# Moving the per-head D skip product of the paired groups from the vector engine to the scalar engine, with its semaphore waits

A Trainium2 kernel in raw Bass, reviewed for correctness before it was run.

## The reference

~~~python
import numpy as np
import jax
import jax.numpy as jnp
def _softmax(x, axis=-1):
    return jax.nn.softmax(x, axis=axis)
def _gelu(x):
    return jax.nn.gelu(x, approximate=True)
def _silu(x):
    return jax.nn.silu(x)
def _sigmoid(x):
    return jax.nn.sigmoid(x)
def _layernorm(x, axis=-1, eps=1e-05):
    m = jnp.mean(x, axis=axis, keepdims=True)
    v = jnp.var(x, axis=axis, keepdims=True)
    return (x - m) / jnp.sqrt(v + eps)
def _scatter_add(tgt, idx, src, axis=0):
    return tgt.at[idx].add(src)
def _segment_sum(src, seg, n):
    return jax.ops.segment_sum(src, seg, n)
kernel_name = 'mk_prb_d1_jaxref_r4_1b7da6'
def setup_inputs(seed: int=0):
    np.random.seed(seed)
    _w = jnp.asarray
    def _L0_attn_setup():
        import jax, jax.numpy as jnp
        import numpy as np
        from jax import lax
        H = 64
        P = 64
        N = 128
        G = 8
        K = 4
        D_MODEL = 1024
        I = H * P
        GN = G * N
        CONV_DIM = I + 2 * GN
        PROJ = I + CONV_DIM + H
        EPS = 1e-05
        GROUP_SIZE = I // G
        def _reference_tuple_inner(hidden_states, in_proj_w, conv_weight, conv_bias, dt_bias, A_log, D, norm_weight, out_proj_w):
            B, L, _ = hidden_states.shape
            proj = jnp.einsum('bld,pd->blp', hidden_states, in_proj_w)
            gate = proj[..., :I]
            hbc = proj[..., I:I + CONV_DIM]
            dt = proj[..., -H:]
            pad = jnp.pad(hbc, ((0, 0), (K - 1, 0), (0, 0)))
            conv = conv_bias
            for k in range(K):
                conv = conv + pad[:, k:k + L, :] * conv_weight[:, k]
            xBC = jax.nn.silu(conv)
            x = xBC[..., :I].reshape(B, L, H, P)
            Bm = xBC[..., I:I + GN].reshape(B, L, G, N)
            Cm = xBC[..., I + GN:].reshape(B, L, G, N)
            hpg = H // G
            B_h = jnp.repeat(Bm, hpg, axis=2)
            C_h = jnp.repeat(Cm, hpg, axis=2)
            dt_p = jax.nn.softplus(dt + dt_bias)
            A = -jnp.exp(A_log)
            dA = jnp.exp(dt_p * A)
            dtx = dt_p[..., None] * x
            def step(state, inp):
                dA_t, dtx_t, B_t, C_t = inp
                state = state * dA_t[..., None, None] + dtx_t[..., None] * B_t[:, :, None, :]
                y_t = jnp.einsum('bhpn,bhn->bhp', state, C_t)
                return (state, y_t)
            xs = (jnp.moveaxis(dA, 1, 0), jnp.moveaxis(dtx, 1, 0), jnp.moveaxis(B_h, 1, 0), jnp.moveaxis(C_h, 1, 0))
            state0 = jnp.zeros((B, H, P, N), jnp.float32)
            final_state, ys = lax.scan(step, state0, xs)
            y = jnp.moveaxis(ys, 0, 1) + x * D[None, None, :, None]
            y = y.reshape(B, L, I)
            yg = y.reshape(B, L, G, GROUP_SIZE)
            var = jnp.mean(yg * yg, axis=-1, keepdims=True)
            yn = (yg * lax.rsqrt(var + EPS)).reshape(B, L, I) * norm_weight
            yn = yn * jax.nn.silu(gate)
            out = jnp.einsum('bli,di->bld', yn, out_proj_w)
            conv_state_new = jnp.moveaxis(hbc[:, L - (K - 1):, :], 1, 2)
            return (out, conv_state_new, final_state)
        key = jax.random.key(seed)
        ks = jax.random.split(key, 6)
        B, L = (2, 512)
        s = 0.02
        return {'hidden_states': jax.random.normal(ks[0], (B, L, D_MODEL), jnp.float32), 'in_proj_w': jax.random.normal(ks[1], (PROJ, D_MODEL), jnp.float32) * s, 'conv_weight': jax.random.normal(ks[2], (CONV_DIM, K), jnp.float32) * s, 'conv_bias': jnp.zeros((CONV_DIM,), jnp.float32), 'dt_bias': jnp.ones((H,), jnp.float32), 'A_log': jnp.log(jnp.arange(1, H + 1, dtype=jnp.float32)), 'D': jnp.ones((H,), jnp.float32), 'norm_weight': jnp.ones((I,), jnp.float32), 'out_proj_w': jax.random.normal(ks[3], (D_MODEL, I), jnp.float32) * s}
    _L0_attn_in = _L0_attn_setup()
    def _L0_ffn_setup():
        import jax, jax.numpy as jnp
        import numpy as np
        NUM_EXPERTS = 8
        TOP_K = 2
        RANK = 16
        LORA_ALPHA = 32
        SCALING = LORA_ALPHA / RANK
        key = jax.random.key(seed)
        ks = jax.random.split(key, 6)
        B, S, D_IN, D_OUT = (4, 512, 1024, 1024)
        x = jax.random.normal(ks[0], (B, S, D_IN), dtype=jnp.float32)
        W_base = jax.random.normal(ks[1], (D_OUT, D_IN), dtype=jnp.float32) * 0.02
        b_base = jax.random.normal(ks[2], (D_OUT,), dtype=jnp.float32) * 0.02
        W_router = jax.random.normal(ks[3], (NUM_EXPERTS, D_IN), dtype=jnp.float32) * 0.02
        A = jax.random.normal(ks[4], (NUM_EXPERTS, RANK, D_IN), dtype=jnp.float32) * 0.02
        Bm = jax.random.normal(ks[5], (D_OUT, RANK), dtype=jnp.float32) * 0.02
        Bm = jnp.broadcast_to(Bm, (NUM_EXPERTS, D_OUT, RANK)) * jnp.arange(1, NUM_EXPERTS + 1, dtype=jnp.float32)[:, None, None] * 0.2
        return {'x': x, 'W_base': W_base, 'b_base': b_base, 'W_router': W_router, 'A': A, 'B': Bm}
    _L0_ffn_in = _L0_ffn_setup()
    _d = {'L0_attn_hidden_states': _L0_attn_in['hidden_states'], 'L0_attn_in_proj_w': _L0_attn_in['in_proj_w'], 'L0_attn_conv_weight': _L0_attn_in['conv_weight'], 'L0_attn_conv_bias': _L0_attn_in['conv_bias'], 'L0_attn_dt_bias': _L0_attn_in['dt_bias'], 'L0_attn_A_log': _L0_attn_in['A_log'], 'L0_attn_D': _L0_attn_in['D'], 'L0_attn_norm_weight': _L0_attn_in['norm_weight'], 'L0_attn_out_proj_w': _L0_attn_in['out_proj_w'], 'L0_ffn_W_base': _L0_ffn_in['W_base'], 'L0_ffn_b_base': _L0_ffn_in['b_base'], 'L0_ffn_W_router': _L0_ffn_in['W_router'], 'L0_ffn_A': _L0_ffn_in['A'], 'L0_ffn_B': _L0_ffn_in['B']}
    _x0 = _d['L0_attn_hidden_states']
    _d['L0_attn_hidden_states'] = jax.random.normal(jax.random.fold_in(jax.random.key(seed), 1), (1, 2048, 1024), dtype=_x0.dtype)
    del _x0
    return _d
def reference(L0_attn_hidden_states, L0_attn_in_proj_w, L0_attn_conv_weight, L0_attn_conv_bias, L0_attn_dt_bias, L0_attn_A_log, L0_attn_D, L0_attn_norm_weight, L0_attn_out_proj_w, L0_ffn_W_base, L0_ffn_b_base, L0_ffn_W_router, L0_ffn_A, L0_ffn_B):
    def _L0_attn_ref(hidden_states, in_proj_w, conv_weight, conv_bias, dt_bias, A_log, D, norm_weight, out_proj_w):
        import jax, jax.numpy as jnp
        import numpy as np
        from jax import lax
        H = 64
        P = 64
        N = 128
        G = 8
        K = 4
        D_MODEL = 1024
        I = H * P
        GN = G * N
        CONV_DIM = I + 2 * GN
        PROJ = I + CONV_DIM + H
        EPS = 1e-05
        GROUP_SIZE = I // G
        def _reference_tuple_inner(hidden_states, in_proj_w, conv_weight, conv_bias, dt_bias, A_log, D, norm_weight, out_proj_w):
            B, L, _ = hidden_states.shape
            proj = jnp.einsum('bld,pd->blp', hidden_states, in_proj_w)
            gate = proj[..., :I]
            hbc = proj[..., I:I + CONV_DIM]
            dt = proj[..., -H:]
            pad = jnp.pad(hbc, ((0, 0), (K - 1, 0), (0, 0)))
            conv = conv_bias
            for k in range(K):
                conv = conv + pad[:, k:k + L, :] * conv_weight[:, k]
            xBC = jax.nn.silu(conv)
            x = xBC[..., :I].reshape(B, L, H, P)
            Bm = xBC[..., I:I + GN].reshape(B, L, G, N)
            Cm = xBC[..., I + GN:].reshape(B, L, G, N)
            hpg = H // G
            B_h = jnp.repeat(Bm, hpg, axis=2)
            C_h = jnp.repeat(Cm, hpg, axis=2)
            dt_p = jax.nn.softplus(dt + dt_bias)
            A = -jnp.exp(A_log)
            dA = jnp.exp(dt_p * A)
            dtx = dt_p[..., None] * x
            def step(state, inp):
                dA_t, dtx_t, B_t, C_t = inp
                state = state * dA_t[..., None, None] + dtx_t[..., None] * B_t[:, :, None, :]
                y_t = jnp.einsum('bhpn,bhn->bhp', state, C_t)
                return (state, y_t)
            xs = (jnp.moveaxis(dA, 1, 0), jnp.moveaxis(dtx, 1, 0), jnp.moveaxis(B_h, 1, 0), jnp.moveaxis(C_h, 1, 0))
            state0 = jnp.zeros((B, H, P, N), jnp.float32)
            final_state, ys = lax.scan(step, state0, xs)
            y = jnp.moveaxis(ys, 0, 1) + x * D[None, None, :, None]
            y = y.reshape(B, L, I)
            yg = y.reshape(B, L, G, GROUP_SIZE)
            var = jnp.mean(yg * yg, axis=-1, keepdims=True)
            yn = (yg * lax.rsqrt(var + EPS)).reshape(B, L, I) * norm_weight
            yn = yn * jax.nn.silu(gate)
            out = jnp.einsum('bli,di->bld', yn, out_proj_w)
            conv_state_new = jnp.moveaxis(hbc[:, L - (K - 1):, :], 1, 2)
            return (out, conv_state_new, final_state)
        return _reference_tuple_inner(hidden_states, in_proj_w, conv_weight, conv_bias, dt_bias, A_log, D, norm_weight, out_proj_w)[0]
    def _L0_ffn_ref(x, W_base, b_base, W_router, A, B):
        import jax, jax.numpy as jnp
        import numpy as np
        NUM_EXPERTS = 8
        TOP_K = 2
        RANK = 16
        LORA_ALPHA = 32
        SCALING = LORA_ALPHA / RANK
        bs, seq, d_in = x.shape
        T = bs * seq
        xf = x.reshape(T, d_in)
        base = xf @ W_base.T + b_base
        logits = xf @ W_router.T
        rw, sel = jax.lax.top_k(logits, TOP_K)
        rw = jax.nn.softmax(rw, axis=-1)
        onehot = jax.nn.one_hot(sel, NUM_EXPERTS, dtype=rw.dtype)
        w = jnp.einsum('tk,tke->te', rw, onehot)
        h = jnp.einsum('td,erd->ter', xf, A)
        lora = jnp.einsum('ter,te,eor->to', h, w, B) * SCALING
        return (base + lora).reshape(bs, seq, -1)
    x = L0_attn_hidden_states
    xn = _layernorm(x, axis=-1)
    x = x + _L0_attn_ref(xn, L0_attn_in_proj_w, L0_attn_conv_weight, L0_attn_conv_bias, L0_attn_dt_bias, L0_attn_A_log, L0_attn_D, L0_attn_norm_weight, L0_attn_out_proj_w) + _L0_ffn_ref(xn, L0_ffn_W_base, L0_ffn_b_base, L0_ffn_W_router, L0_ffn_A, L0_ffn_B)
    return x
_drawn_inputs = setup_inputs
def setup_inputs(seed=0):
    import zlib
    import numpy as np
    out = dict(_drawn_inputs(seed))
    spreads = {'L0_attn_conv_bias': (0.0, 0.1),
     'L0_attn_dt_bias': (1.0, 0.6),
     'L0_attn_D': (1.0, 0.2),
     'L0_attn_norm_weight': (1.0, 0.2)}
    factors = {'L0_attn_A_log': 8.0, 'L0_ffn_b_base': 3.958}
    for name, (base, spread) in spreads.items():
        noise = np.random.default_rng([zlib.crc32(name.encode()), seed]).standard_normal(out[name].shape)
        drawn = base * np.exp(spread * noise) if base else spread * noise
        out[name] = jnp.asarray(drawn.astype(out[name].dtype))
    for name, factor in factors.items():
        out[name] = (out[name] * factor).astype(out[name].dtype)
    return out
~~~

## The kernel before

This version passed the check below.

Parts that the change does not touch are left out, as marked.

~~~python
import concourse.bass as bass
from concourse import mybir
from contextlib import ExitStack
F32 = mybir.dt.float32
F32R = mybir.dt.float32r
U32 = mybir.dt.uint32
ALU = mybir.AluOpType
ACT = mybir.ActivationFunctionType
L, DM, H, P, N, G = 2048, 1024, 64, 64, 128, 8
I = H * P
HPG = H // G
GC = I // G
TB = 512
NQ = L // TB
Q = 128
NC = TB // Q
KD = DM // 128
XT = GC // 128
NSET = XT + 2
KZ = GC // 128
OT = DM // 128
NE, RANK = 8, 16
EPS = 1e-5
LOG_ZERO = -104.0
NCONST = NSET * 4 + NSET + XT
BIAS0, NORM0 = 4 * NSET, 5 * NSET
PER_G = 14
SLOTS = 1 + NSET + 10 + 6 * PER_G + 17 + 4
K_DT, K_FIRST = 0, 1
K_X = 11
K_OUT = 7
K_TAIL = 20
def k_gate(g_is_0, j):
    return (7 if g_is_0 else 3) + j
NO_GROUP = -1
N_MADE = 16
ACT_EV = 1 + NSET + G * XT + (G - 1) * NSET
DVE_EV = (G - 1) * OT + (1 + OT) + OT
PREPS = G + 1
S_STEPS = NC + 2
LN_STEPS = 4
CR_DENSE, CR_EVAC, CR_2 = 4, 2, 2
def layer_kernel(nc, x_tok, x_tr, w_slots, group_const, dt_bias, a_log, d_skip, b_base, lora_b, out_tr):
    ctx = ExitStack()
    with ctx:
        def sb(name, shape, dt=F32):
            return ctx.enter_context(nc.sbuf_tensor(name, shape, dt))
        def pb(name):
            return ctx.enter_context(nc.psum_tensor(name, [128, 512], F32))
        def sem(name):
            return ctx.enter_context(nc.semaphore(name))
# ... lines 52 to 59 left out
        BC = [sb(f"BC{i}", [128, 2, TB]) for i in range(2)]
        BT, CT = ([bc[:, i, :] for bc in BC] for i in range(2))
# ... lines 62 to 75 left out
        E = sb("E", [128, HPG, Q])
# ... lines 77 to 122 left out
        DT = H + NE
# ... lines 124 to 128 left out
        cum_dram = nc.dram_tensor("cum_scratch", [NC, H, Q], F32).ap()
        w_split = nc.dram_tensor("w_split", [2 * SLOTS, 128, 1024], F32).ap()
# ... lines 131 to 220 left out
        def grp(q, g):
            return q * G + g
        def chunk(q, g, c):
            return q * (G * NC) + g * NC + c
        def carry_n(q, g, c, first_block):
            if first_block:
                return g * (NC - 1) + c
# ... lines 228 to 232 left out
        def upd_n(q, g, c, last_block):
            if last_block:
                return q * (G * NC) + g * (NC - 1) + (c + 1)
            return chunk(q, g, c) + 1
        def xt_n(q, g, c):
            return (q - 1) * (2 * (G - 1)) + (g - 1) * 2 + (c // 2 + 1)
        def bt_n(q, g):
            return (q - 1) * (G - 1) + g
        def half_of(two, c):
            return c % 2 if two else 0
        def state_at(g, c):
# ... lines 244 to 246 left out
        DT_ACT, DT_DVE, RT_DVE = 7, 19, 19
        block = ctx.enter_context(nc.Block())
        @block.sync
        def _(sp):
# ... lines 251 to 261 left out
            def block_body(q, first_block, last_block):
# ... lines 263 to 292 left out
                if not last_block:
                    sp.wait_ge(py_done, chunk(q, 6, 3) + 1)
                    sp.wait_ge(gate_done, grp(q, 7) * XT + XT)
                    load_x(q + 1, 0, x_next)
# ... lines 297 to 314 left out
        def _(pool):
            n_made = 0
            def made(ins):
                nonlocal n_made
                n_made += 1
                ins.then_inc(const_made, 1)
            made(nc.gpsimd.memset(ident[:], 0.0))
            made(nc.gpsimd.memset(causal[:], 1.0))
# ... lines 323 to 366 left out
            def block_body(q, first_block, last_block):
# ... lines 368 to 373 left out
                def chunk_pre(g, p, c):
# ... lines 375 to 379 left out
                    pool.wait_ge(s_upd, grp(q, g) * S_STEPS + (c + 2 if c else 1))
                    pool.wait_ge(cs_hi, carry_n(q, g, c, first_block))
                    S_c = state_at(g, c)
                    for lo_part, raw, hi_part in ((C_lo, CT[p][:, c * Q:(c + 1) * Q], C_hi), (S_lo, S_c, S_hi)):
                        ins = nc.gpsimd.tensor_tensor(lo_part[:], raw, hi_part[:].bitcast(F32), ALU.subtract)
                    ins.then_inc(cs_lo, 1)
                    if not (last_block and c == NC - 1):
                        pool.wait_ge(cs_lo, carry_n(q, g, c, first_block))
                        nc.gpsimd.tensor_tensor(S_cur[:].rearrange("n (h p) -> n h p", h=HPG),
                                                S_c.rearrange("n (h p) -> n h p", h=HPG),
# ... lines 390 to 396 left out
                def inv_rms(g, c, two=False):
                    r = half_of(two, c)
                    n = chunk(q, g, c)
                    pool.wait_ge(sq_done, n + 1 + 1)
                    nc.gpsimd.tensor_tensor(rstd[:, r, 0:1], ssq[:, r:r + 1], eps_t[:, 0:1], ALU.add).then_inc(rstd_done, 1)
                    pool.wait_ge(rstd_done, n * 2 + 1)
# ... lines 403 to 490 left out
        def _(act):
# ... lines 492 to 494 left out
            def split_hi(s, h):
                nc.scalar.activation(w_hl[s][:, h, 0, :], w_raw[s][:, 512 * h:512 * h + 512], ACT.Copy).then_inc(hi_done, 1)
            def ln_high(b, i, banks=ln_banks):
                for h in range(2):
# ... lines 499 to 502 left out
            def ln_apply_first(i):
                act.wait_ge(ln_bias, i * 2 + 2)
                nc.scalar.activation(xn_first[i], x_first[i], ACT.Identity, bias=ln_b[:, i, 1:2], scale=ln_r[:, i, 1:2])\
                    .then_inc(xn_act_done, 1)
            def split_first(s):
# ... lines 508 to 520 left out
            def block_body(q, first_block, last_block):
                n_dt = 0
                def dt_step(ins):
                    nonlocal n_dt
                    n_dt += 1
                    ins.then_inc(dt_act, 1)
                def dt_wait():
                    act.wait_ge(dt_act, q * DT_ACT + n_dt)
# ... lines 529 to 536 left out
                def ev_conv(g, k, j, b, p):
# ... lines 538 to 543 left out
                    if j == 0:
                        act.wait_ge(consts_ready, q * PREPS + g + 2)
                        act.wait_ge(prep_done, q * PREPS + g + 2)
                    nc.scalar.activation(conv_in[r][:, 0:3], halo_in[:, j, :], ACT.Copy)
                    nc.scalar.activation(conv_in[r][:, 3:3 + TB], b[:], ACT.Copy)
                    nc.scalar.activation(halo_out[:, j, :], b[:, TB - 3:TB], ACT.Copy)
                    nc.scalar.activation(conv_u[r], b[:], ACT.Identity, bias=const_g[p][:, BIAS0 + j:BIAS0 + j + 1],
                                         scale=const_g[p][:, 4 * j + 3:4 * j + 4]).then_inc(evac_act, 1)
                def tanh_conv(g, j):
                    act.wait_ge(taps, (post_n(q, g + 1, j)) * 3)
                    nc.scalar.activation(conv_in[j % 2][:, 0:TB], conv_u[j % 2], ACT.Tanh).then_inc(tanh_done, 1)
                def ev_gate(g, first, j, p, two=False):
# ... lines 556 to 562 left out
                    if j == 0:
                        act.wait_ge(consts_ready, q * PREPS + g + 2)
                    nc.scalar.activation(conv_in[j % 2][:, 0:TB], b[:], ACT.Tanh, scale=0.5)
                    nc.scalar.activation(conv_u[j % 2], b[:], ACT.Copy,
                                         scale=const_g[p][:, NORM0 + j:NORM0 + j + 1]).then_inc(evac_act, 1)
                def load_cum(g, c):
                    act.dma_start(cum_b[c % 2][:], cum_dram[c, bass.ds(g * HPG, HPG), :].unsqueeze(0)
                                  .broadcast_to([128, HPG, Q])).then_inc(cumb_loaded[c % 2], 16)
                def chunk_1(g, p, c, last=False, behind_exp=None, two=False):
                    n, E_c = chunk(q, g, c), E_2[half_of(two, c)]
                    E_flat = E_c.rearrange("p h t -> p (h t)")
                    act.wait_ge(s1, n * 2 + 2)
                    if two:
                        act.wait_ge(bt_done, bt_n(q, g))
                    nc.scalar.activation(B_hi[:], B_tm[:, c, :] if two else pCB[:, 0:N], ACT.Copy).then_inc(ck_evac, 1)
                    if not (first_block and c == 0):
                        nc.scalar.activation(C_hi[:], CT[p][:, c * Q:(c + 1) * Q], ACT.Copy)
                    if not (first_block and c == 0):
                        act.wait_ge(s_upd, grp(q, g) * S_STEPS + (c + 2 if c else 1))
                        nc.scalar.activation(S_hi[:], state_at(g, c), ACT.Copy).then_inc(cs_hi, 1)
                    if c == 0:
                        act.wait_ge(prep_done, q * PREPS + g + 2)
                    act.wait_ge(cumb_loaded[c % 2], (q * (2 * G) + g * 2 + (c // 2 + 1)) * 16)
                    for h in range(HPG):
                        ins = nc.scalar.activation(E_c[:, h, :], cum_b[c % 2][:, h, :], ACT.Relu, scale=-1.0,
                                                   bias=tok_g[:, 4 * NC + c, h:h + 1])
                        if h % 4 == 3:
                            ins.then_inc(relu_done, 1)
                    for h in range(2):
                        act.wait_ge(relu_done, n * 2 + (h + 1))
                        nc.scalar.activation(E_flat[:, 512 * h:512 * h + 512], E_flat[:, 512 * h:512 * h + 512], ACT.Exp,
                                             scale=-1.0).then_inc(exp_done, 1)
                    if behind_exp is not None:
                        behind_exp()
                    if not (last_block and c == NC - 1):
                        act.wait_ge(xw_done, n * 2 + 2)
                        nc.scalar.activation(wx_hi[:], wx[:], ACT.Copy).then_inc(wx_hi_done, 1)
                    if c >= 1 and not two:
                        normalize(g, c - 1)
                    if c < 2:
                        load_cum(g, c + 2)
                    elif not last:
                        load_cum(g + 1, c - 2)
                def mean_square(g, c, two=False):
                    n, r = chunk(q, g, c), half_of(two, c)
                    act.wait_ge(y_done, n + 1 + 1)
                    nc.scalar.activation(yn[c % 2][:] if two else xD[:], y_2[r], ACT.Square, scale=float(GC) ** -0.5,
                                         accum_out=ssq[:, r:r + 1]).then_inc(sq_done, 1)
                def normalize(g, c, two=False):
                    n, r = chunk(q, g, c), half_of(two, c)
                    act.wait_ge(rstd_done, n * 2 + 2)
                    nc.scalar.activation(yn[c % 2][:], y_2[r], ACT.Copy, scale=rstd[:, r, 1:2]).then_inc(yn_done, 1)
                def z_high(g, c):
                    act.wait_ge(z_done, chunk(q, g, c) * 2 + (1 + 4))
                    nc.scalar.activation(z_hi[:, :, c * Q:(c + 1) * Q], z_t[:], ACT.Copy).then_inc(zhi_done, 1)
                split(0, K_DT)
                act.wait_ge(dense_done, dense_n(q, 0, K_DT, 1))
                nc.scalar.activation(dtT, bank[0][0:DT, :], ACT.Copy).then_inc(evac_act, 1)
                def first_unit(j, tanh=True):
                    split(0, K_FIRST + j)
                    ev_conv(-1, K_FIRST + j, j, bank[(1 + j) % 2], 1)
                    if j >= 1 and tanh:
                        tanh_conv(-1, j - 1)
                first_unit(0)
                act.wait_ge(dt_dve, q * DT_DVE + 1)
                dt_step(nc.scalar.activation(t_e, t_v, ACT.Abs))
                dt_wait()
                dt_step(nc.scalar.activation(t_e, t_e, ACT.Exp, scale=-1.0))
                first_unit(1)
                first_unit(2)
# ... lines 633 to 635 left out
                act.wait_ge(cum_done, q + 1)
                dt_step(nc.scalar.activation(tk_cum, pY[:, 0:NC * H], ACT.Copy))
                dt_step(nc.scalar.activation(tk_ecum, pY[:, 0:NC * H], ACT.Exp))
                dt_step(nc.scalar.activation(tk_elast, pY[:, NC * H:2 * NC * H], ACT.Exp))
# ... lines 640 to 643 left out
                act.wait_ge(cumT_done, q + 1)
                dt_step(nc.scalar.activation(t_cumT, pU[0:H, :], ACT.Copy))
                dt_wait()
                act.dma_start(cum_dram.rearrange("c h t -> h c t"), t_cumT.rearrange("h (c t) -> h c t", c=NC))\
# ... lines 648 to 664 left out
                def router_copy():
                    act.wait_ge(wT_done, q + 1)
                    nc.scalar.activation(w_tok[:], pU[:], ACT.Copy).then_inc(w_tok_ready, 1)
                def group(g, p, first=False, last=False, behind_first=False):
                    def gate_unit(j):
# ... lines 670 to 741 left out
                    if not (first and first_block):
                        mean_square(g, 3)
                    if last:
                        normalize(7, 3)
                        x_unit(7)
                        z_high(7, 3)
                        x_unit(8)
                    else:
                        tanh_conv(g, 5)
                def paired_group(g, p, second=True, last=False):
                    def gate_unit(j):
                        ev_gate(g, False, j, p, True)
                    def x_unit(j):
                        if j >= 1:
                            tanh_conv(g, j - 1)
                        ev_conv(g, K_X + j, j, turn_bank(12 + j), p)
                    gate_unit(0)
                    normalize(g - 1, 3, second)
                    gate_unit(1)
                    chunk_1(g, p, 0, last, two=True)
                    z_high(g - 1, 3)
                    gate_unit(2)
                    gate_unit(3)
                    chunk_1(g, p, 1, last, two=True)
                    if last:
                        router_copy()
                    mean_square(g, 0, True)
                    mean_square(g, 1, True)
                    chunk_1(g, p, 2, last, two=True)
                    normalize(g, 0, True)
                    normalize(g, 1, True)
                    if not last:
                        x_unit(0)
                    z_high(g, 0)
                    if not last:
                        ev_conv(g, K_X + 1, 1, turn_bank(12 + 1), p)
                        tanh_conv(g, 0)
                    chunk_1(g, p, 3, last, two=True)
                    z_high(g, 1)
                    if not last:
                        x_unit(2)
                        x_unit(3)
                        x_unit(4)
                    mean_square(g, 2, True)
                    mean_square(g, 3, True)
                    if last:
                        normalize(7, 2, True)
                        normalize(7, 3, True)
                        z_high(7, 2)
                        z_high(7, 3)
                    else:
                        normalize(g, 2, True)
                        x_unit(5)
                        z_high(g, 2)
                        tanh_conv(g, 5)
                group(0, 0, first=True)
                if first_block:
                    for g in range(1, G - 1):
                        group(g, g % 2, behind_first=g == 1)
                else:
# ... lines 802 to 826 left out
        def _(pe):
# ... lines 828 to 845 left out
            def block_body(q, first_block, last_block):
# ... lines 847 to 867 left out
                def gate_unit(g, first, j, two=False):
                    k = k_gate(first, j)
                    if two and j == 0 and g == 1:
                        pe.wait_ge(xd_done, chunk(q, 0, NC - 1) + 1 + 1)
                    elif two:
                        pe.wait_ge(evac_act, act_n(q, g - 1, 7 + j) if j < 3 else act_n(q, g, j - 3))
# ... lines 874 to 899 left out
                def out_units(g, m, tail=False, two=False):
                    k = (K_TAIL if tail else K_OUT) + m
                    for h in range(2):
                        i = 2 * m + h
                        ahead = 3 if two else 2
                        if i >= ahead:
                            pe.wait_ge(evac_dve, tail_n(q, i - ahead) if tail else out_n(q, g, i - ahead))
                        elif tail:
                            pe.wait_ge(evac_dve, ffn_n(q, NE + 1 - ahead + i))
                        else:
                            pe.wait_ge(evac_act, act_n(q, g, XT - ahead + i))
                        if i == 0:
                            pe.wait_ge(z_done, chunk(q, g if tail else g - 1, 3) * 2 + (2 + 4))
                        weights(g, k, h)
                        b = turn_bank((0 if tail else 4) + i) if two else bank[((K_TAIL if tail else 3) + i) % 2]
                        for t in range(KZ):
                            mm = three(b[:], w(k, 4 * h + t), (z_hi[:, t, :], z_lo[:, t, :]), t == 0, t == KZ - 1)
                        mm.then_inc(dense_done, 1)
                def chunk_1(g, c, p, x_by_dve=False, b_by_dve=False):
                    n = chunk(q, g, c)
                    cs = slice(c * Q, (c + 1) * Q)
                    if c == 0:
                        pe.wait_ge(post, post_n(q, g, NSET - 1))
                    pe.wait_ge(xd_done, n + 1)
                    if x_by_dve:
                        pe.wait_ge(m_done, n * 2)
                    if not x_by_dve:
                        for j in range(XT):
                            mm = nc.tensor.transpose(pX[:, j * 128:(j + 1) * 128], xT[p][:, j, cs], ident[:])
                        mm.then_inc(s1, 1)
                    if not b_by_dve:
                        mm = nc.tensor.transpose(pCB[:, 0:N], BT[p][:, cs], ident[:])
                    if x_by_dve and not b_by_dve:
                        mm.then_inc(s1, 1)
                    nc.tensor.matmul(pCB[:, N:N + Q], BT[p][:, cs], CT[p][:, cs], start=True, stop=True)\
                        .then_inc(s1, 2 if x_by_dve and b_by_dve else 1)
                def chunk_2s(g, c):
                    if first_block and c == 0:
                        return
                    pe.wait_ge(cs_lo, carry_n(q, g, c, first_block))
                    pe.wait_ge(y_s, carry_n(q, g, c, first_block))
                    three(pS[:], (C_hi[:], C_lo[:]), (S_hi[:], S_lo[:]), True, True).then_inc(ps_done, 1)
                def chunk_2y(g, c, two=False):
                    n, r = chunk(q, g, c), half_of(two, c)
                    pY_c, E_c, dtx_c = (pY, pD0)[r], E_2[r], dtx_2[r]
                    if r == 0:
                        pe.wait_ge(y_done, n + 1)
                    else:
                        pe.wait_ge(z_done, n * 2 + (1 + 4 - 4))
                    pe.wait_ge(xw_done, n * 2 + 1)
                    for h in range(HPG):
                        if h % 4 == 0:
                            pe.wait_ge(m_done, n * 2 + (h // 4 + 1))
# ... lines 953 to 959 left out
                def chunk_2b(g, c, after_router=False):
                    n = chunk(q, g, c)
                    if last_block and c == NC - 1:
                        return
# ... lines 964 to 969 left out
                def chunk_3(g, c, after_router=False, two=False):
                    n = chunk(q, g, c)
                    if after_router:
                        pe.wait_ge(rt_dve, q * RT_DVE + 9)
# ... lines 974 to 1146 left out
        def _(dve):
# ... lines 1148 to 1192 left out
            dve.wait_ge(zeroed, 2)
            def heads(t):
                return t.rearrange("t (h p) -> t h p", h=HPG)
            def per_head(kind, c):
                return tok_g[:, kind * NC + c, :].unsqueeze(2).broadcast_to([128, HPG, P])
            def block_body(q, first_block, last_block):
                n_dt = n_rt = 0
                def dt_step(ins, wait=True):
                    nonlocal n_dt
                    n_dt += 1
                    ins.then_inc(dt_dve, 1)
                    if wait:
                        dve.wait_ge(dt_dve, q * DT_DVE + n_dt)
                def rt_step(ins, wait=True):
                    nonlocal n_rt
                    n_rt += 1
                    ins.then_inc(rt_dve, 1)
                    if wait:
                        dve.wait_ge(rt_dve, q * RT_DVE + n_rt)
# ... lines 1212 to 1230 left out
                def gate_tile(g, j, first):
                    if j == 0 and not first:
                        dve.wait_ge(z_done, chunk(q, g - 1, 3) * 2 + (1 + 4))
                    dve.wait_ge(evac_act, act_n(q, g, j))
                    nc.vector.scalar_tensor_tensor(out=gate[:, j, :], in0=conv_in[j % 2][:, 0:TB], scalar=1.0,
                                                   in1=conv_u[j % 2], op0=ALU.add, op1=ALU.mult).then_inc(gate_done, 1)
                def x_rows(g, c, p, first, end):
                    if first == 0:
                        dve.wait_ge(post, post_n(q, g, XT - 1))
                        dve.wait_ge(xd_done, chunk(q, g, c) + 1)
                    for f in range(first, end):
                        for k in range(4):
                            src = xT[p][32 * f:32 * f + 32, :, :].rearrange("n j (c t) -> n j c t", c=NC)
                            dst = x_tm[32 * k:32 * k + 32, :, :].rearrange("p c (j i) -> p j c i", j=XT)
                            ins = nc.vector.transpose(dst[:, :, :, 32 * f:32 * f + 32], src[:, :, c:c + 2, 32 * k:32 * k + 32])
                    if end == 4:
                        ins.then_inc(xt_done, 1)
                def B_rows(g, p, first, end):
                    if first == 0:
                        dve.wait_ge(post, post_n(q, g, XT))
                        dve.wait_ge(ck_evac, chunk(q, g, 0))
                        dve.wait_ge(bl_done, chunk(q, g, 0))
                    for f in range(first, end):
                        for k in range(4):
                            src = BT[p][32 * f:32 * f + 32, :].rearrange("n (c t) -> n c t", c=NC)[:, :, 32 * k:32 * k + 32]
                            ins = nc.vector.transpose(B_tm[32 * k:32 * k + 32, :, 32 * f:32 * f + 32], src)
                    if end == 4:
                        ins.then_inc(bt_done, 1)
                def chunk_1_x(g, c, two=False):
                    n = chunk(q, g, c)
                    updates = not (last_block and c == NC - 1)
                    if c == 0:
                        dve.wait_ge(prep_done, q * PREPS + g + 2)
                    x_c = x_tm[:, c % 2, :] if two else pX[:]
                    if two:
                        dve.wait_ge(xt_done, xt_n(q, g, c))
                    else:
                        dve.wait_ge(s1, n * 2 + 1)
                    nc.vector.tensor_tensor(heads(dtx_2[half_of(two, c)]), heads(x_c), per_head(0, c), ALU.mult)\
                        .then_inc(xw_done, 1 if updates else 2)
                    if updates:
                        nc.vector.tensor_tensor(heads(wx[:]), heads(x_c), per_head(1, c), ALU.mult).then_inc(xw_done, 1)
                def chunk_1_cb(g, c, two=False):
                    n = chunk(q, g, c)
                    dve.wait_ge(ck_evac, n + 1)
                    nc.vector.tensor_tensor(CBm, pCB[:, N:N + Q], causal[:], ALU.mult).then_inc(cbm_done, 1)
                    nc.vector.tensor_tensor(B_lo[:], B_tm[:, c, :] if two else pCB[:, 0:N], B_hi[:].bitcast(F32), ALU.subtract)\
                        .then_inc(bl_done, 1)
                def skip(g, c, two=False):
                    n = chunk(q, g, c)
                    x_c = x_tm[:, c % 2, :] if two else pX[:]
                    if not two or c == 0:
                        dve.wait_ge(sq_done, n + 1)
                    nc.vector.tensor_tensor(heads(xD_2[half_of(two, c)]), heads(x_c), D_g[:].unsqueeze(2).broadcast_to([128, HPG, P]),
                                            ALU.mult).then_inc(xd_done, 1)
                def chunk_1_rest(g, c):
                    chunk_1_cb(g, c)
                    skip(g, c)
                def chunk_1(g, c):
                    chunk_1_x(g, c)
                    chunk_1_rest(g, c)
                def masked(g, c, two=False):
                    n, E_c = chunk(q, g, c), E_2[half_of(two, c)]
                    dve.wait_ge(cbm_done, n + 1)
                    for h in range(2):
                        dve.wait_ge(exp_done, n * 2 + (h + 1))
                        nc.vector.tensor_tensor(E_c[:, 4 * h:4 * h + 4, :], E_c[:, 4 * h:4 * h + 4, :],
                                                CBm.unsqueeze(1).broadcast_to([128, 4, Q]), ALU.mult).then_inc(m_done, 1)
                def y_state(g, c, two=False):
                    n, y_c = chunk(q, g, c), y_2[half_of(two, c)]
                    if first_block and c == 0:
                        return
                    dve.wait_ge(yn_done, n if two and c > 0 else n + 1)
                    dve.wait_ge(ps_done, carry_n(q, g, c, first_block))
                    nc.vector.tensor_tensor(heads(y_c), heads(pS[:]), per_head(2, c), ALU.mult).then_inc(y_s, 1)
                def y_skip(g, c, two=False):
                    n, r = chunk(q, g, c), half_of(two, c)
                    if first_block and c == 0:
                        return
                    dve.wait_ge(xd_done, n + 1 + 1)
                    dve.wait_ge(y_s, carry_n(q, g, c, first_block) + 1)
                    nc.vector.tensor_tensor(y_2[r], y_2[r], xD_2[r], ALU.add).then_inc(y_x, 1)
                def y_intra(g, c, two=False):
                    n, r = chunk(q, g, c), half_of(two, c)
                    dve.wait_ge(py_done, n + 1)
                    if first_block and c == 0:
                        dve.wait_ge(yn_done, n + 1)
                        dve.wait_ge(xd_done, n + 1 + 1)
                        nc.vector.tensor_tensor(y[:], pY[:], xD[:], ALU.add).then_inc(y_done, 1)
                        return
                    dve.wait_ge(y_x, carry_n(q, g, c, first_block))
                    nc.vector.tensor_tensor(y_2[r], y_2[r], (pY, pD0)[r][:], ALU.add).then_inc(y_done, 1)
                def chunk_2(g, c):
# ... lines 1324 to 1341 left out
                def gated(g, c):
                    n = chunk(q, g, c)
                    if c == 0:
                        dve.wait_ge(gate_done, grp(q, g) * XT + XT)
# ... lines 1346 to 1349 left out
                def gated_lo(g, c):
                    n = chunk(q, g, c)
                    dve.wait_ge(zhi_done, n + 1)
                    cs = slice(c * Q, (c + 1) * Q)
# ... lines 1354 to 1376 left out
                def prep(g):
                    nc.vector.tensor_scalar(tok_g[:], tok[:, :, bass.ds(g * HPG, HPG)], 1.0, None, ALU.mult)
                    nc.vector.tensor_scalar(D_g[:], D_all[:, bass.ds(g * HPG, HPG)], 1.0, None, ALU.mult)
                    nc.vector.tensor_scalar(halo[:, bass.ds(g, 1), :, :].rearrange("p a j t -> p (a j t)"),
                                            halo_out[:].rearrange("p j t -> p (j t)"), 1.0, None, ALU.mult)
# ... lines 1382 to 1449 left out
                def router_weights():
# ... lines 1451 to 1459 left out
                    for s in range(2):
                        rt_step(nc.vector.tensor_tensor(rw[:, s], rw[:, s], pr[:, 2 + s, :].unsqueeze(2)
                                                        .broadcast_to([128, NC, NE]), ALU.mult), wait=s == 1)
                    rt_step(nc.vector.tensor_tensor(rw[:, 2], rw[:, 0], rw[:, 1], ALU.add))
                    rt_step(nc.vector.tensor_copy(w_tok[:].rearrange("t (e r) -> t e r", r=RANK),
                                                  rw[:, 2].rearrange("p i e -> p (i e)").unsqueeze(2)
                                                  .broadcast_to([128, NC * NE, RANK])), wait=False)
                    assert n_rt == RT_DVE, n_rt
                def group(g, p, first=False, last=False, behind_first=False):
# ... lines 1469 to 1571 left out
                    if last and not last_block:
                        ln_stats(q + 1, 0)
                        ln_stats(q + 1, 1)
                    x = [4, 5] if first or last else [3, 4]
                    if first:
                        x_low(4)
# ... lines 1578 to 1617 left out
                        if not (first and first_block):
                            silu(g, 5, 1 - p)
                        if not first_block:
                            B_rows(g + 1, 1 - p, 0, 4)
                        prep(g + 1)
                def paired_group(g, p, second=True, last=False):
                    def x_unit(j):
                        if last:
                            ffn_evac(j, True)
                        else:
                            conv_taps(g, j, p)
                            if j >= 1:
                                silu(g, j - 1, 1 - p)
                    j_first = 1 if last else 0
                    x_rows(g, 0, p, 1 if second else 0, 4)
                    chunk_1_x(g, 0, True)
                    gated(g - 1, 3)
                    chunk_1_cb(g, 0, True)
                    gated_lo(g - 1, 3)
                    gate_tile(g, 0, False)
                    gate_tile(g, 1, False)
                    skip(g, 0, True)
                    masked(g, 0, True)
                    gate_tile(g, 2, False)
                    if last:
                        router_weights()
                    y_state(g, 0, True)
                    y_skip(g, 0, True)
                    gate_tile(g, 3, False)
                    state(g, 0)
                    dve.wait_ge(acc_loaded, (q + 1) * 64)
                    chunk_1_x(g, 1, True)
                    out_adds(g, 0, halves=(0,), two=True)
                    skip(g, 1, True)
                    x_rows(g, 2, p, 0, 1)
                    out_adds(g, 0, halves=(1,), two=True)
                    x_rows(g, 2, p, 1, 2)
                    if not last:
                        consts_next(g, p)
                    out_adds(g, 1, halves=(0,), two=True)
                    chunk_1_cb(g, 1, True)
                    x_rows(g, 2, p, 2, 3)
                    out_adds(g, 1, halves=(1,), two=True)
                    masked(g, 1, True)
                    x_rows(g, 2, p, 3, 4)
                    out_adds(g, 2, halves=(0,), two=True)
                    y_state(g, 1, True)
                    out_adds(g, 2, halves=(1,), two=True)
                    y_skip(g, 1, True)
                    state(g, 1)
                    y_intra(g, 0, True)
                    y_intra(g, 1, True)
                    chunk_1_x(g, 2, True)
                    chunk_1_cb(g, 2, True)
                    out_adds(g, 3, halves=(0,), two=True)
                    skip(g, 2, True)
                    out_adds(g, 3, halves=(1,), two=True)
                    masked(g, 2, True)
                    if last:
                        x_unit(0)
                        x_unit(1)
                    gated(g, 0)
                    y_state(g, 2, True)
                    y_skip(g, 2, True)
                    state(g, 2)
                    if not last:
                        x_unit(0)
                    gated_lo(g, 0)
                    chunk_1_x(g, 3, True)
                    x_unit(j_first + 1)
                    gated(g, 1)
                    chunk_1_cb(g, 3, True)
                    skip(g, 3, True)
                    masked(g, 3, True)
                    gated_lo(g, 1)
                    if last and not last_block:
                        ln_stats(q + 1, 0)
                        ln_stats(q + 1, 1)
                    x_unit(j_first + 2)
                    x_unit(j_first + 3)
                    if last and not last_block:
                        ln_apply(q + 1, 0)
                        ln_apply(q + 1, 1)
                    y_state(g, 3, True)
                    y_skip(g, 3, True)
                    state(g, 3)
                    y_intra(g, 2, True)
                    y_intra(g, 3, True)
                    x_unit(j_first + 4)
                    if not last:
                        x_rows(g + 1, 0, 1 - p, 0, 1)
                    x_unit(j_first + 5)
                    if not last:
                        B_rows(g + 1, 1 - p, 0, 2)
# ... lines 1712 to 1793 left out
def kernel(**inputs):
# ... lines 1795 to 1813 left out
    args = [nc.dram_tensor(n, v.shape, mybir.dt.from_np(v.dtype), kind="ExternalInput").ap() for n, v in arrays.items()]
    args.append(nc.dram_tensor("out_tr_dram", (NQ, 128, OT, TB), F32, kind="ExternalOutput").ap())
# ... lines 1816 to 1820 left out
~~~

## The change

In the paired groups of blocks 1 to 3, the product xD = x * D leaves the vector engine, which carries the most work there. The scalar engine computes it as eight `ACT.Copy` activations, one per head, each with a per-partition scale taken from `D_g`. The new ACT `skip` waits for the transposed x rows (`xt_done`) and for the last reader of its `xD_2` half (`y_x`), then raises `xd_done` as before. The tensor engine's paired `chunk_1` drops its `xd_done` wait and keeps its `m_done` wait, and the unpaired groups keep the vector version.

~~~diff
--- before.py
+++ after.py
@@ -602,8 +602,15 @@
                     if c < 2:
                         load_cum(g, c + 2)
                     elif not last:
                         load_cum(g + 1, c - 2)
+                def skip(g, c):
+                    act.wait_ge(xt_done, xt_n(q, g, c))
+                    act.wait_ge(y_x, carry_n(q, g, c, False) - (1 if g == 1 and c == 0 else 2))
+                    for h in range(HPG):
+                        ins = nc.scalar.activation(xD_2[c % 2][:, h * P:(h + 1) * P], x_tm[:, c % 2, h * P:(h + 1) * P], ACT.Copy,
+                                                   scale=D_g[:, h:h + 1])
+                    ins.then_inc(xd_done, 1)
                 def mean_square(g, c, two=False):
                     n, r = chunk(q, g, c), half_of(two, c)
                     act.wait_ge(y_done, n + 1 + 1)
                     nc.scalar.activation(yn[c % 2][:] if two else xD[:], y_2[r], ACT.Square, scale=float(GC) ** -0.5,
@@ -759,25 +766,29 @@
                     normalize(g - 1, 3, second)
                     gate_unit(1)
                     chunk_1(g, p, 0, last, two=True)
                     z_high(g - 1, 3)
+                    skip(g, 0)
                     gate_unit(2)
                     gate_unit(3)
+                    skip(g, 1)
                     chunk_1(g, p, 1, last, two=True)
                     if last:
                         router_copy()
                     mean_square(g, 0, True)
                     mean_square(g, 1, True)
                     chunk_1(g, p, 2, last, two=True)
                     normalize(g, 0, True)
                     normalize(g, 1, True)
+                    skip(g, 2)
                     if not last:
                         x_unit(0)
                     z_high(g, 0)
                     if not last:
                         ev_conv(g, K_X + 1, 1, turn_bank(12 + 1), p)
                         tanh_conv(g, 0)
                     chunk_1(g, p, 3, last, two=True)
+                    skip(g, 3)
                     z_high(g, 1)
                     if not last:
                         x_unit(2)
                         x_unit(3)
@@ -919,11 +930,12 @@
                     n = chunk(q, g, c)
                     cs = slice(c * Q, (c + 1) * Q)
                     if c == 0:
                         pe.wait_ge(post, post_n(q, g, NSET - 1))
-                    pe.wait_ge(xd_done, n + 1)
                     if x_by_dve:
                         pe.wait_ge(m_done, n * 2)
+                    else:
+                        pe.wait_ge(xd_done, n + 1)
                     if not x_by_dve:
                         for j in range(XT):
                             mm = nc.tensor.transpose(pX[:, j * 128:(j + 1) * 128], xT[p][:, j, cs], ident[:])
                         mm.then_inc(s1, 1)
@@ -1275,14 +1287,11 @@
                     dve.wait_ge(ck_evac, n + 1)
                     nc.vector.tensor_tensor(CBm, pCB[:, N:N + Q], causal[:], ALU.mult).then_inc(cbm_done, 1)
                     nc.vector.tensor_tensor(B_lo[:], B_tm[:, c, :] if two else pCB[:, 0:N], B_hi[:].bitcast(F32), ALU.subtract)\
                         .then_inc(bl_done, 1)
-                def skip(g, c, two=False):
-                    n = chunk(q, g, c)
-                    x_c = x_tm[:, c % 2, :] if two else pX[:]
-                    if not two or c == 0:
-                        dve.wait_ge(sq_done, n + 1)
-                    nc.vector.tensor_tensor(heads(xD_2[half_of(two, c)]), heads(x_c), D_g[:].unsqueeze(2).broadcast_to([128, HPG, P]),
+                def skip(g, c):
+                    dve.wait_ge(sq_done, chunk(q, g, c) + 1)
+                    nc.vector.tensor_tensor(heads(xD[:]), heads(pX[:]), D_g[:].unsqueeze(2).broadcast_to([128, HPG, P]),
                                             ALU.mult).then_inc(xd_done, 1)
                 def chunk_1_rest(g, c):
                     chunk_1_cb(g, c)
                     skip(g, c)
@@ -1635,9 +1644,8 @@
                     chunk_1_cb(g, 0, True)
                     gated_lo(g - 1, 3)
                     gate_tile(g, 0, False)
                     gate_tile(g, 1, False)
-                    skip(g, 0, True)
                     masked(g, 0, True)
                     gate_tile(g, 2, False)
                     if last:
                         router_weights()
@@ -1647,9 +1655,8 @@
                     state(g, 0)
                     dve.wait_ge(acc_loaded, (q + 1) * 64)
                     chunk_1_x(g, 1, True)
                     out_adds(g, 0, halves=(0,), two=True)
-                    skip(g, 1, True)
                     x_rows(g, 2, p, 0, 1)
                     out_adds(g, 0, halves=(1,), two=True)
                     x_rows(g, 2, p, 1, 2)
                     if not last:
@@ -1669,9 +1676,8 @@
                     y_intra(g, 1, True)
                     chunk_1_x(g, 2, True)
                     chunk_1_cb(g, 2, True)
                     out_adds(g, 3, halves=(0,), two=True)
-                    skip(g, 2, True)
                     out_adds(g, 3, halves=(1,), two=True)
                     masked(g, 2, True)
                     if last:
                         x_unit(0)
@@ -1686,9 +1692,8 @@
                     chunk_1_x(g, 3, True)
                     x_unit(j_first + 1)
                     gated(g, 1)
                     chunk_1_cb(g, 3, True)
-                    skip(g, 3, True)
                     masked(g, 3, True)
                     gated_lo(g, 1)
                     if last and not last_block:
                         ln_stats(q + 1, 0)
~~~

## The check

The check is the build for the chip, then a run in the instruction-level simulator with its race detector on. The run must end, and the outputs must be finite and agree with the reference within bounds. The ways it can end:

A. it passes
B. a data race: two accesses to the same memory (SBUF, PSUM or DRAM) that nothing orders, a PSUM bank conflict among them
C. a semaphore race: a wait that different increments can meet, or an increment or clear that is not ordered with a wait and can change what the wait sees
D. deadlock or hang: instructions wait on each other for ever, whether the build finds the cycle, the simulator stops, or the run times out
E. NaN or inf turns up in an output or on the way
F. wrong values: finite, but they differ from the reference by more than the check allows
G. a read of memory that was never written or still holds another tile's data, or an access out of bounds
H. the build refuses the kernel: no space, an operand or instruction that the hardware rules do not allow, or a check of the builder such as low-precision accumulation
I. the chip stops the program with an error

## The review, before the run

**Counts on `xd_done`.** There is still one increment per chunk, on the eighth activation. Two engines now raise it, so the handovers matter.
- DVE to ACT: `skip(1, 0)` waits `y_x >= carry_n - 1`, which is `y_skip(0, 3)`. That op itself waited for `xd_done` of (0,3).
- ACT to DVE: the next block's `skip(0, 0)` waits `sq_done`, raised by ACT's `mean_square(7, 3)` after its `skip(7, 3)`.

The increments are therefore totally ordered.

**`xD_2` reuse.** `y_x` counts one per carry with no bias. `- 2` is the previous user of the same half: (g,2) waits for (g,0), and, for g > 1, (g,1) waits for (g-1,3). At (1,0) the previous user of `xD` is (0,3), hence `- 1`. The ACT scratch write to `xD` in `mean_square(0, 3)` is ordered because `normalize(g - 1, 3, second)` waits `rstd_done`, which follows `sq_done`. Safe.

**`D_g`.** ACT `chunk_1` at c == 0 waits `prep_done` before `skip(g, 0)`. The next `prep` must follow `y_state(g, 3)`, because it also rewrites `tok_g`. `y_skip(g, 3)`, directly behind, waits for ACT's `skip(g, 3)`. Safe.

**PE.** Dropping `xd_done` in the paired `chunk_1` loses nothing. `m_done >= n * 2` means `masked(n-1)` has finished, and that is issued after `chunk_1_cb(n-1)`, the DVE reader of `pCB`. `pX` at g == 1 is still guarded in `gate_unit`.

**Deadlock.**
- `y_skip(g, 0)` needs ACT past `z_high(g - 1, 3)`, which DVE fed earlier.
- `x_rows(g, 2)` needs ACT past `gate_unit(3)`, whose buffers are freed by `gate_tile(g, 1)`, issued earlier.
- `y_skip(g, 2)` needs `normalize(g, 1)`. Pool must already serve that before `chunk_pre(g, 3)`, since ACT raises `cs_hi` for chunk 3 only afterwards.

No cycle found.

**Operands and numerics.** `ACT.Copy` with a `[128,1]` scale is already used in `normalize`. All data is fp32 and the product is the same.

**`x_tm` overwritten by `x_rows(g, 2, ...)`: least trust.** These transposes write both halves of `x_tm`. The earlier readers are:
- ACT's `skip(g, 0)` and `skip(g, 1)`;
- DVE's `chunk_1_x(g, 0)` and `chunk_1_x(g, 1)`.

The only relevant guard is `dve.wait_ge(xd_done, chunk(q, g, c) + 1)`. Before the change that increment came from DVE's own `skip(g, 1)`, issued after `chunk_1_x(g, 1)`. Its completion therefore showed that both multiplies reading `x_tm[:, 1, :]` were finished.

Now the increment comes from ACT's `skip(g, 1)`, which waits only for `xt_done` and `y_x` of (g-1,3). ACT does not wait for `xw_done` of chunk (g,1) until `chunk_1(g, 1)`, which is after that `skip`.

On DVE the sequence is now `chunk_1_x(g, 1)`, one `out_adds` half, then the transposes. The PE result that `out_adds` waits for cannot depend on chunk 1's `chunk_2y`, because `masked(g, 1)` comes later on DVE. `chunk_1_x(g, 0)` is covered through `y_s`; `chunk_1_x(g, 1)` is not.

No semaphore path joins the read of `x_tm[:, 1]` to its overwrite; only DVE issue order does. The code elsewhere does not rely on issue order for a read followed by a write on one engine:
- `B_rows` waits for DVE's own `bl_done`;
- `gate_tile` waits for DVE's own `z_done`;
- Pool waits for its own `cs_lo` before it decays `S_cur`.

That suggests the detector demands completion here too. The first trip would be block 1, group 1. The values would probably be right, so a race report is the likely outcome. A self-wait on `xw_done >= chunk(q, g, 1) * 2 + 2` before these transposes would close it.

The other overwrite, `x_rows(g + 1, 0, ...)`, is safe: `y_skip(g, 3)` waits DVE's own `y_s`, which is later than `chunk_1_x(g, 3)`.

The remaining doubt is whether the detector accepts program order for a same-engine write after read, and whether the unseen body of `out_adds` holds a wait.

Chances: A 30, B 58, C 3, D 4, E 0, F 2, G 1, H 2, I 0.

Forecast: B.

## The result

The version failed with a data race.

~~~text
RaceCondition: Single-core race (core 0)
WRITE(x_tm) without proper synchronization with prior op READ(x_tm) which is DVE instruction #1138, but this WRITE is only synchronized with DVE instructions through #1133.
Prior Instruction I-30963 : DVE TensorTensor out=[dt.float32@wx_set:[[512, 128], [1, 512]]] in=[dt.float32@x_tm_set+512:[[1024, 128], [1, 512]], dt.float32@tok_g_set+40:[[160, 128], [1, 8], [0, 64]]] op=AluOpType.mult  update:S[xw_done]++1
Current Instruction I-30979 : DVE StreamTranspose wait:S[xd_done]>=R[DVE_tmp_30976] out=[dt.float32@x_tm_set:[[1024, 32], [128, 4], [512, 2], [1, 32]]] in=[dt.float32@xT1_set+256:[[2048, 32], [512, 4], [128, 2], [1, 32]]] 
~~~

## The repair

A later version passed the same check. Against the failing version:

~~~diff
--- before.py
+++ after.py
@@ -1244,18 +1244,19 @@
                     if j == 0 and not first:
                         dve.wait_ge(z_done, chunk(q, g - 1, 3) * 2 + (1 + 4))
                     dve.wait_ge(evac_act, act_n(q, g, j))
                     nc.vector.scalar_tensor_tensor(out=gate[:, j, :], in0=conv_in[j % 2][:, 0:TB], scalar=1.0,
                                                    in1=conv_u[j % 2], op0=ALU.add, op1=ALU.mult).then_inc(gate_done, 1)
                 def x_rows(g, c, p, first, end):
                     if first == 0:
                         dve.wait_ge(post, post_n(q, g, XT - 1))
                         dve.wait_ge(xd_done, chunk(q, g, c) + 1)
+                        dve.wait_ge(xw_done, chunk(q, g, c) * 2)
                     for f in range(first, end):
                         for k in range(4):
                             src = xT[p][32 * f:32 * f + 32, :, :].rearrange("n j (c t) -> n j c t", c=NC)
                             dst = x_tm[32 * k:32 * k + 32, :, :].rearrange("p c (j i) -> p j c i", j=XT)
                             ins = nc.vector.transpose(dst[:, :, :, 32 * f:32 * f + 32], src[:, :, c:c + 2, 32 * k:32 * k + 32])
                     if end == 4:
                         ins.then_inc(xt_done, 1)
                 def B_rows(g, p, first, end):
                     if first == 0:
~~~

## Why

**Where it happens.** The message can be read back to two lines.

- The prior read takes `x_tm_set+512`, the second half of `x_tm`, and writes `wx`. Its other operand starts at `tok_g_set+40`. `per_head(1, c)` selects row `1 * NC + c`, and each row holds 8 values, so `(4 + c) * 8 = 40` gives c = 1. This is the second multiply of `chunk_1_x(g, 1, True)`.
- The current write is a transpose from `xT1_set+256`. With 128 columns per chunk, 256 means c = 2. The output offset 0 means f = 0 and k = 0. This is the first transpose of `x_rows(g, 2, p, 0, 1)` in a group with p = 1. Its output has `[512, 2]`, so it writes both halves of `x_tm`.

**What used to order them.** `x_rows` guards its first transposes with `dve.wait_ge(xd_done, chunk(q, g, c) + 1)`. `y_skip` waits for its own chunk's product at `n + 1 + 1`. So `chunk(q, g, 2) + 1` means that every skip through (g,1) has finished.

Before the change, `skip(g, 1, True)` ran on the vector engine after `chunk_1_x(g, 1, True)`. Its `xd_done` increment therefore also showed that both multiplies in front of it were finished. The wait protected two sets of readers, although its name speaks of one.

**What the change removed.** The increment now comes from the scalar engine's `skip(g, 1)`. That function waits for `xt_done` and for `y_x` at `carry_n - 2`, which for c = 1 is `y_skip` of (g-1,3). In scalar order it stands before `chunk_1(g, 1, ...)`, where the first wait on chunk 1's `xw_done` is found. The scalar engine can therefore raise `xd_done` without having seen the multiplies of chunk 1.

The wait on `xd_done` now shows that the scalar engine's reads of `x_tm` are over, and says nothing of the vector engine's multiplies of chunk 1. This is the message: the read is `DVE instruction #1138`, and the write is synchronized only `through #1133`. Program order on the vector engine still puts the multiply first, but the detector does not count that as completion.

**The repair.** One line is added under `first == 0`: `dve.wait_ge(xw_done, chunk(q, g, c) * 2)`. Each chunk raises `xw_done` by two: one per multiply, or two on the first when there is no `wx`. For c = 2 the target is `chunk(q, g, 1) * 2 + 2`, so both multiplies of (g,1) must have completed.

It waits on the very reads that the transposes overwrite, so it restores the missing order rather than hiding the report. The existing `xd_done` wait stays and is still needed for the scalar engine's reads.

The same line also acts at `x_rows(g + 1, 0, ...)`, where it waits for the multiplies of (g,3). The reported race is not at that place. There `y_skip(g, 3, True)` already waits for `y_s`, raised by an op issued after `chunk_1_x(g, 3, True)`. The repair changes nothing else: the scalar `skip`, the moved `xd_done` wait on the tensor engine and the removed vector skips passed as they were.

**Not settled.** p = 1 fits any odd paired group, and the wait value is held in a register, so neither of these gives the block and the group. Whether the outputs of the failing version would have been right was not run.

## On a chip

No harm on a chip is shown. The Trainium skill's page "VectorE: DVE Perf Modes" measures stale data between two instructions only for a read after a write on one engine with no wait, and reports that one intervening vector op removes it; here a write follows a read on one in-order queue, with an `out_adds` call between them. No measurement of that case is shown, so the evidence establishes only that the checker objects.

## The review in hindsight

The review was right, in both the place and the mechanism. The deciding step was to ask what the unchanged wait in `x_rows` had been proving: "Before the change that increment came from DVE's own `skip(g, 1)`, issued after `chunk_1_x(g, 1)`."

It then followed the new producer and found that ACT's `skip(g, 1)` sees only `xt_done` and an older `y_x`, before any wait on chunk 1's `xw_done`. To judge whether issue order would be enough, it looked at how the code treats the same situation elsewhere, as in `B_rows` with its own `bl_done`. The wait it proposed, `xw_done >= chunk(q, g, 1) * 2 + 2`, is for c = 2 the same number as the repair's.

"The first trip would be block 1, group 1" agrees with `xT1` in the message, but the message does not name the trip.

## What to carry to other kernels

When an op moves to another engine and takes its semaphore increment with it, list every wait on that semaphore and ask what each one proved about the old engine's earlier instructions. Here a wait on the completion increment of a later vector instruction also covered the vector reads issued before it, and such cover can go when the increment moves. This simulator's race detector did not accept issue order on the vector engine as the end of an earlier read. Before an overwrite by an engine instruction, check that the completion of each reader, those on the writer's own engine included, is covered by some wait or an explicit drain, directly or through a later increment.
